# Hand-synchronised five-engine kernel for a pre-norm GNN layer plus two Chebyshev convolutions, with fp32r hi/lo splits and software-pipelined panel epilogues

A Trainium2 kernel in raw Bass, reviewed for correctness before it was run.

## The reference

~~~python
import numpy as np
import jax
import jax.numpy as jnp
def _softmax(x, axis=-1):
    return jax.nn.softmax(x, axis=axis)
def _gelu(x):
    return jax.nn.gelu(x, approximate=True)
def _silu(x):
    return jax.nn.silu(x)
def _sigmoid(x):
    return jax.nn.sigmoid(x)
def _layernorm(x, axis=-1, eps=1e-05):
    m = jnp.mean(x, axis=axis, keepdims=True)
    v = jnp.var(x, axis=axis, keepdims=True)
    return (x - m) / jnp.sqrt(v + eps)
def _scatter_add(tgt, idx, src, axis=0):
    return tgt.at[idx].add(src)
def _segment_sum(src, seg, n):
    return jax.ops.segment_sum(src, seg, n)
kernel_name = 'mk_adj_preln_d2_adj_r2_030b0f'
def setup_inputs(seed: int=0):
    np.random.seed(seed)
    _w = jnp.asarray
    def _rec_inputs():
        import jax
        import jax.numpy as jnp
        _gk = jax.random.key(seed)
        x = -0.0005207 + 1.001 * jax.random.normal(jax.random.fold_in(_gk, 1), (4096, 128), jnp.float32)
        _a = jax.random.bernoulli(jax.random.fold_in(_gk, 2), 0.000488281, (4096, 4096))
        _a = jnp.logical_or(_a, jnp.swapaxes(_a, -1, -2))
        _a = jnp.logical_or(_a, jnp.eye(4096, dtype=bool))
        _af = _a.astype(jnp.float32)
        _af = _af * jax.random.uniform(jax.random.fold_in(_gk, 3), (4096, 4096), jnp.float32, 0.05, 1)
        adj = _af
        return (x, adj)
    x, adj = _rec_inputs()
    def _L0_gnn_setup():
        import jax, jax.numpy as jnp
        import numpy as np
        IN_DIM = 128
        OUT_DIM = 128
        N = 8192
        key = jax.random.key(seed)
        k_x, k_adj, k_w, k_b = jax.random.split(key, 4)
        x = jax.random.normal(k_x, (N, IN_DIM), dtype=jnp.float32)
        adj = jax.random.uniform(k_adj, (N, N), dtype=jnp.float32)
        bound = 1.0 / np.sqrt(2 * IN_DIM)
        W = jax.random.uniform(k_w, (OUT_DIM, 2 * IN_DIM), dtype=jnp.float32, minval=-bound, maxval=bound)
        b = jax.random.uniform(k_b, (OUT_DIM,), dtype=jnp.float32, minval=-bound, maxval=bound)
        return {'x': x, 'adj': adj, 'W': W, 'b': b}
    _L0_gnn_all = _L0_gnn_setup()
    _L0_gnn_in = {k: v for k, v in _L0_gnn_all.items() if k in ('W', 'b')}
    del _L0_gnn_all
    def _L1_gnn_setup():
        import jax, jax.numpy as jnp
        import numpy as np
        N, D_IN, D_HID, D_OUT, K = (5000, 128, 128, 128, 3)
        def cheb_conv(x, L, W, b):
            Tx0 = x
            out = Tx0 @ W[0]
            Tx1 = L @ x
            out = out + Tx1 @ W[1]
            for k in range(2, W.shape[0]):
                Tx2 = 2.0 * (L @ Tx1) - Tx0
                out = out + Tx2 @ W[k]
                Tx0, Tx1 = (Tx1, Tx2)
            return out + b
        key = jax.random.key(seed)
        ks = jax.random.split(key, 4)
        x = jax.random.normal(ks[0], (N, D_IN), dtype=jnp.float32)
        L = jax.random.normal(ks[1], (N, N), dtype=jnp.float32) / jnp.sqrt(jnp.float32(N))
        W0 = jax.random.normal(ks[2], (K, D_IN, D_HID), dtype=jnp.float32) / jnp.sqrt(jnp.float32(D_IN))
        b0 = jnp.zeros((D_HID,), dtype=jnp.float32)
        W1 = jax.random.normal(ks[3], (K, D_HID, D_OUT), dtype=jnp.float32) / jnp.sqrt(jnp.float32(D_HID))
        b1 = jnp.zeros((D_OUT,), dtype=jnp.float32)
        return {'x': x, 'L': L, 'W0': W0, 'b0': b0, 'W1': W1, 'b1': b1}
    _L1_gnn_all = _L1_gnn_setup()
    _L1_gnn_in = {k: v for k, v in _L1_gnn_all.items() if k in ('W0', 'b0', 'W1', 'b1')}
    del _L1_gnn_all
    return {'x': x, 'adj': adj, 'L0_gnn_W': _L0_gnn_in['W'], 'L0_gnn_b': _L0_gnn_in['b'], 'L1_gnn_W0': _L1_gnn_in['W0'], 'L1_gnn_b0': _L1_gnn_in['b0'], 'L1_gnn_W1': _L1_gnn_in['W1'], 'L1_gnn_b1': _L1_gnn_in['b1']}
def reference(x, adj, L0_gnn_W, L0_gnn_b, L1_gnn_W0, L1_gnn_b0, L1_gnn_W1, L1_gnn_b1):
    import jax
    import jax.numpy as jnp
    def _L0_gnn_ref(x, adj, W, b):
        import jax, jax.numpy as jnp
        import numpy as np
        IN_DIM = 128
        OUT_DIM = 128
        N = 8192
        h_N = jnp.matmul(adj, x)
        h_cat = jnp.concatenate([x, h_N], axis=-1)
        out = jnp.maximum(jnp.einsum('nd,od->no', h_cat, W) + b, 0.0)
        return out
    def _L1_gnn_ref(x, L, W0, b0, W1, b1):
        import jax, jax.numpy as jnp
        import numpy as np
        N, D_IN, D_HID, D_OUT, K = (5000, 128, 128, 128, 3)
        def cheb_conv(x, L, W, b):
            Tx0 = x
            out = Tx0 @ W[0]
            Tx1 = L @ x
            out = out + Tx1 @ W[1]
            for k in range(2, W.shape[0]):
                Tx2 = 2.0 * (L @ Tx1) - Tx0
                out = out + Tx2 @ W[k]
                Tx0, Tx1 = (Tx1, Tx2)
            return out + b
        h = jax.nn.elu(cheb_conv(x, L, W0, b0))
        h = jax.nn.elu(cheb_conv(h, L, W1, b1))
        return h
    h = jnp.maximum(_layernorm(x, axis=-1), 0.0)
    x = x + _L0_gnn_ref(h, adj, L0_gnn_W, L0_gnn_b)
    h = jnp.maximum(_layernorm(x, axis=-1), 0.0)
    x = x + _L1_gnn_ref(h, adj, L1_gnn_W0, L1_gnn_b0, L1_gnn_W1, L1_gnn_b1)
    return x
_drawn_inputs = setup_inputs
def setup_inputs(seed=0):
    import zlib
    import numpy as np
    out = dict(_drawn_inputs(seed))
    spreads = {'L1_gnn_b0': (0.0, 0.649), 'L1_gnn_b1': (0.0, 0.8)}
    factors = {}
    for name, (base, spread) in spreads.items():
        noise = np.random.default_rng([zlib.crc32(name.encode()), seed]).standard_normal(out[name].shape)
        drawn = base * np.exp(spread * noise) if base else spread * noise
        out[name] = jnp.asarray(drawn.astype(out[name].dtype))
    for name, factor in factors.items():
        out[name] = (out[name] * factor).astype(out[name].dtype)
    return out
~~~

## The kernel

A first version; none has passed the check yet.

The kernel runs five adjacency products over 4096 nodes. It streams transposed adjacency tiles, keeps one tile per panel resident in SBUF, and splits every operand into an fp32r high part and low part, so that three fast matmuls replace one fp32 matmul. The Chebyshev recurrence is folded into the weights W0−W2, W1 and 2·W2, and each convolution needs two products. While the PE works on one panel, the epilogue of the previous panel (layer norm, the middle step, ELU or the final residual) is spread over the sixteen tile slots. All ordering is by hand-counted semaphores.

~~~python
from contextlib import ExitStack
import concourse.bass as bass
from concourse import mybir
F32 = mybir.dt.float32
F32R = mybir.dt.float32r
ALU = mybir.AluOpType
ACT = mybir.ActivationFunctionType
P = 128
N = 4096
BLOCKS = N // P
PANEL = 1024
PANELS = N // PANEL
TILE = 2 * PANEL
TILES = BLOCKS // 2
KEPT = TILES - 1
GROUP = 512
GROUPS = N // GROUP
RAW_SLOTS = 3
SPLIT_SLOTS = 2
EPS = 1e-5
AFTER = ["LN", "MID", "ELU", "MID", "LAST"]
W_SELF, W_NEIGH = 0, 1
W_ZERO = {0: 2, 1: 5}
W_ONE = {0: 3, 1: 6}
W_TWO = {0: 4, 1: 7}
WEIGHTS = 8
def pair_place(product, panel, g, again=0):
    if product < 0:
        return 2 * panel + g
    if product == 0:
        return GROUPS + 4 * panel + 2 * again + g
    return 3 * GROUPS + GROUPS * (product - 1) + 2 * panel + g
def build(nc, x, adj_tiles, w0t, w1, w2, b0, b1, b2, out):
    with ExitStack() as ctx:
        def sb(name, shape, dt=F32):
            return ctx.enter_context(nc.sbuf_tensor(name, shape, dt))
        def sem(name):
            return ctx.enter_context(nc.semaphore(name))
        s_hi = [sb(f"s_hi{i}", [P, N], F32R) for i in range(2)]
        s_lo = [sb(f"s_lo{i}", [P, N], F32R) for i in range(2)]
        rest = sb("rest", [P, N])
        xres = sb("xres", [P, N])
        raw = sb("raw", [P, RAW_SLOTS, TILE])
        kept = sb("kept", [P, PANELS * TILE])
        a_hi = sb("a_hi", [P, SPLIT_SLOTS, TILE], F32R)
        a_lo = sb("a_lo", [P, SPLIT_SLOTS, TILE], F32R)
        w_hi = sb("w_hi", [P, WEIGHTS, P], F32R)
        w_lo = sb("w_lo", [P, WEIGHTS, P], F32R)
        pair_hi = sb("pair_hi", [P, GROUP], F32R)
        pair_lo = sb("pair_lo", [P, GROUP], F32R)
        pre = sb("pre", [P, GROUP])
        expo = sb("expo", [P, GROUP])
        act_out = sb("act_out", [P, GROUP])
        ident = sb("ident", [P, P])
        bias0 = sb("bias0", [P, P])
        bias_col = sb("bias_col", [P, 2])
        eps = sb("eps", [P, 1])
        stats = sb("stats", [P, BLOCKS, 6])
        meanvar = sb("meanvar", [P, BLOCKS, 2])
        std = sb("std", [P, BLOCKS])
        rstd = sb("rstd", [P, BLOCKS])
        shift = sb("shift", [P, BLOCKS])
        sums = ctx.enter_context(nc.psum_tensor("sums", [P, 2 * PANEL], F32))
        small_a = [ctx.enter_context(nc.psum_tensor(f"small_a{i}", [P, GROUP], F32)) for i in range(2)]
        small_b = [ctx.enter_context(nc.psum_tensor(f"small_b{i}", [P, GROUP], F32)) for i in range(2)]
        x_loaded = [sem(f"x_loaded{i}") for i in range(4)]
        w_loaded = sem("w_loaded")
        bias_loaded = sem("bias_loaded")
        raw_loaded = [sem(f"raw_loaded{i}") for i in range(RAW_SLOTS)]
        kept_loaded = sem("kept_loaded")
        zeros_ready = sem("zeros_ready")
        ident_ready = sem("ident_ready")
        eps_ready = sem("eps_ready")
        w_sub = sem("w_sub")
        w_made = sem("w_made")
        w_hi_ready = sem("w_hi_ready")
        w_lo_ready = sem("w_lo_ready")
        hi_ready = sem("hi_ready")
        lo_ready = sem("lo_ready")
        tile_used = sem("tile_used")
        pair_hi_ready = sem("pair_hi_ready")
        pair_lo_ready = sem("pair_lo_ready")
        pair_used = sem("pair_used")
        stat_hi_ready = sem("stat_hi_ready")
        stat_lo_ready = sem("stat_lo_ready")
        rest_ready = sem("rest_ready")
        pre_ready = sem("pre_ready")
        res_ready = sem("res_ready")
        stats_ready = sem("stats_ready")
        meanvar_ready = sem("meanvar_ready")
        std_ready = sem("std_ready")
        rstd_ready = sem("rstd_ready")
        shift_ready = sem("shift_ready")
        neg_ready = sem("neg_ready")
        expo_ready = sem("expo_ready")
        norm_ready = sem("norm_ready")
        elu_ready = sem("elu_ready")
        turned = sem("turned")
        out_ready = sem("out_ready")
        stored = sem("stored")
        def tiles(product, panel, t):
            return (product * PANELS + panel) * TILES + t + 1
        def stat(product, k):
            return (product + 1) * GROUPS + k + 1
        rest_count = stat
        def norms(product, k):
            return (product + 1) * GROUPS + k + 1
        def elus(product, k):
            return (GROUPS if product == 4 else 0) + k + 1
        def turns(product, k):
            return {-1: 0, 0: 1, 2: 2, 4: 3}[product] * GROUPS + k + 1
        def cols(panel, g):
            return bass.ds(panel * PANEL + g * GROUP, GROUP)
        def sum_cols(panel, g):
            return bass.ds((panel % 2) * PANEL + g * GROUP, GROUP)
        def blk(b):
            return slice(b * P, (b + 1) * P)
        def kept_cols(panel):
            return bass.ds(panel * TILE, TILE)
        def conv(product):
            return 0 if product < 3 else 1
        block = ctx.enter_context(nc.Block())
        @block.sync
        def _(sp):
            def load(product, panel, t):
                if t >= RAW_SLOTS:
                    sp.wait_ge(lo_ready, tiles(product, panel, t - RAW_SLOTS))
                elif not (product == 0 and isinstance(panel, int)):
                    sp.wait_ge(lo_ready, tiles(product, panel - 1, t - RAW_SLOTS + KEPT))
                sp.dma_start(raw[:, t % RAW_SLOTS, :], adj_tiles[bass.ds(panel * TILES + t, 1), :, :]
                             ).then_inc(raw_loaded[t % RAW_SLOTS], 16)
            def load_kept(panel):
                if not isinstance(panel, int):
                    sp.wait_ge(kept_loaded, 16 * panel)
                sp.dma_start(kept[:, kept_cols(panel)], adj_tiles[bass.ds(panel * TILES + KEPT, 1), :, :]
                             ).then_inc(kept_loaded, 16)
            def store(panel):
                sp.wait_ge(out_ready, 2 * panel + 2)
                sp.dma_start(out[:, bass.ds(panel * PANEL, PANEL)],
                             xres[:, bass.ds(panel * PANEL, PANEL)]).then_inc(stored, 16)
            def panel_loads(product, panel, storing=False):
                for t in range(KEPT):
                    load(product, panel, t)
                    if storing and t == KEPT - 1:
                        store(panel - 1)
                if product == 0:
                    load_kept(panel)
            for i in range(4):
                sp.dma_start(xres[:, i * PANEL:(i + 1) * PANEL],
                             x[:, i * PANEL:(i + 1) * PANEL]).then_inc(x_loaded[i], 16)
            for product in range(5):
                panel_loads(product, 0)
                with sp.Fori(1, PANELS) as panel:
                    panel_loads(product, panel, storing=product == 4)
            store(PANELS - 1)
            sp.wait_ge(stored, 16 * PANELS)
        @block.gpsimd
        def _(pool):
            nc.gpsimd.memset(eps[:], EPS).then_inc(eps_ready, 1)
            nc.gpsimd.memset(ident[:], 0.0).then_inc(zeros_ready, 1)
            pool.wait_ge(zeros_ready, 1)
            nc.gpsimd.affine_select(out=ident[:], in_=ident[:], compare_op=ALU.not_equal, fill=1.0,
                                    base=0, pattern=[[-1, P]], channel_multiplier=1
                                    ).then_inc(ident_ready, 1)
        @block.scalar
        def _(act):
            def split_hi(product, panel, t):
                if t == KEPT:
                    if product == 0:
                        act.wait_ge(kept_loaded, 16 * (panel + 1))
                    src = kept[:, kept_cols(panel)]
                else:
                    act.wait_ge(raw_loaded[t % RAW_SLOTS],
                                16 * ((product * PANELS + panel) * (KEPT // RAW_SLOTS) + t // RAW_SLOTS + 1))
                    src = raw[:, t % RAW_SLOTS, :]
                if not (product == 0 and isinstance(panel, int) and t < SPLIT_SLOTS):
                    act.wait_ge(tile_used, tiles(product, panel, t - SPLIT_SLOTS))
                nc.scalar.activation(a_hi[:, t % SPLIT_SLOTS, :], src, ACT.Copy).then_inc(hi_ready, 1)
            def sums_to_pair(product, panel, g):
                act.wait_ge(tile_used, tiles(product, panel, TILES - 1))
                act.wait_ge(pair_used, pair_place(product, panel, g))
                nc.scalar.activation(pair_hi[:], sums[:, sum_cols(panel, g)], ACT.Copy).then_inc(pair_hi_ready, 1)
            def norm_std(product, k, where):
                act.wait_ge(meanvar_ready, 1 if product < 0 else k + 2)
                if product < 0:
                    act.wait_ge(eps_ready, 1)
                nc.scalar.activation(std[:, where], meanvar[:, where, 1], ACT.Sqrt,
                                     bias=eps[:]).then_inc(std_ready, 1)
            def norm_apply(product, panel, g, first):
                k = 2 * panel + g
                act.wait_ge(shift_ready, 1 if product < 0 else k + 2)
                if not (product < 0 and k == 0):
                    act.wait_ge(turned, norms(product, k - 1))
                    act.wait_ge(stat_lo_ready, stat(product, k - 1))
                for b in range(4):
                    last = nc.scalar.activation(act_out[:, blk(b)],
                                                xres[:, bass.ds(panel * PANEL + (4 * g + b) * P, P)], ACT.Relu,
                                                bias=shift[:, first + b:first + b + 1],
                                                scale=rstd[:, first + b:first + b + 1])
                last.then_inc(norm_ready, 1)
                act.wait_ge(norm_ready, norms(product, k))
                nc.scalar.activation(s_hi[(product + 1) % 2][:, cols(panel, g)], act_out[:],
                                     ACT.Copy).then_inc(stat_hi_ready, 1)
            def turned_to_pair(product, panel, g):
                k = 2 * panel + g
                act.wait_ge(turned, turns(product, k))
                act.wait_ge(pair_used, pair_place(product, panel, g, 1))
                nc.scalar.activation(pair_hi[:], small_a[g][:], ACT.Copy).then_inc(pair_hi_ready, 1)
            def rest_from_product(product, panel, g):
                act.wait_ge(pair_used, pair_place(product, panel, g, 1) + 1)
                if product == 0:
                    act.wait_ge(bias_loaded, 48)
                c = 0 if product == 0 else 1
                nc.scalar.activation(rest[:, cols(panel, g)], small_b[g][:], ACT.Identity,
                                     bias=bias_col[:, c:c + 1]).then_inc(rest_ready, 1)
            def after(product, panel, slot):
                kind = AFTER[product]
                for g in range(2):
                    k = 2 * panel + g
                    if kind == "LN":
                        s = slot - 1 - 2 * g
                        if s == 0:
                            sums_to_pair(product, panel, g)
                        if s == 3:
                            norm_std(product, k, slice(4 * g, 4 * g + 4))
                        if s == 5:
                            norm_apply(product, panel, g, 4 * g)
                        if s == 7:
                            turned_to_pair(product, panel, g)
                        if s == 9:
                            rest_from_product(product, panel, g)
                    if kind == "MID":
                        s = slot - 1 - 2 * g
                        if s == 0:
                            sums_to_pair(product, panel, g)
                        if s == 2:
                            act.wait_ge(pair_used, pair_place(product, panel, g) + 1)
                            nc.scalar.activation(s_hi[(product + 1) % 2][:, cols(panel, g)], small_a[g][:],
                                                 ACT.Copy).then_inc(stat_hi_ready, 1)
                    if kind in ("ELU", "LAST"):
                        s = slot - 1 - 3 * g
                        if s == 1:
                            n = elus(product, k)
                            act.wait_ge(pre_ready, GROUPS + n)
                            if not (product == 2 and isinstance(panel, int) and k == 0):
                                act.wait_ge(elu_ready, n - 1)
                            nc.scalar.activation(expo[:], pre[:], ACT.Relu, scale=-1.0).then_inc(neg_ready, 1)
                            act.wait_ge(neg_ready, n)
                            nc.scalar.activation(expo[:], expo[:], ACT.Exp, scale=-1.0).then_inc(expo_ready, 1)
                    if kind == "ELU":
                        if s == 3:
                            act.wait_ge(turned, turns(product, k))
                            nc.scalar.activation(s_hi[(product + 1) % 2][:, cols(panel, g)], small_a[g][:],
                                                 ACT.Copy).then_inc(stat_hi_ready, 1)
                            act.wait_ge(pair_used, pair_place(product, panel, g))
                            nc.scalar.activation(pair_hi[:], act_out[:], ACT.Copy).then_inc(pair_hi_ready, 1)
                        if s == 5:
                            rest_from_product(product, panel, g)
            act.dma_start(rest[:, 0:2 * P], w0t).then_inc(w_loaded, 16)
            act.dma_start(rest[:, 2 * P:5 * P], w1).then_inc(w_loaded, 16)
            act.dma_start(rest[:, 5 * P:8 * P], w2).then_inc(w_loaded, 16)
            act.dma_start(bias0[:], b0).then_inc(bias_loaded, 16)
            act.dma_start(bias_col[:, 0:1], b1).then_inc(bias_loaded, 16)
            act.dma_start(bias_col[:, 1:2], b2).then_inc(bias_loaded, 16)
            act.wait_ge(w_made, 1)
            nc.scalar.activation(w_hi[:, :, :], rest[:, 0:WEIGHTS * P].rearrange("p (w n) -> p w n", n=P),
                                 ACT.Copy).then_inc(w_hi_ready, 1)
            norm_std(-1, 0, slice(0, BLOCKS))
            for t in range(TILES):
                if t % 2 == 0:
                    norm_apply(-1, t // 4, t // 2 % 2, 2 * t)
                split_hi(0, 0, t)
                if t % 2 == 1:
                    turned_to_pair(-1, t // 4, t // 2 % 2)
            for product in range(5):
                if product:
                    for t in range(TILES):
                        split_hi(product, 0, t)
                        after(product - 1, PANELS - 1, t)
                with act.Fori(1, PANELS) as panel:
                    for t in range(TILES):
                        split_hi(product, panel, t)
                        after(product, panel - 1, t)
            for t in range(TILES):
                after(4, PANELS - 1, t)
        @block.vector
        def _(dve):
            def split_lo(product, panel, t):
                dve.wait_ge(hi_ready, tiles(product, panel, t))
                src = kept[:, kept_cols(panel)] if t == KEPT else raw[:, t % RAW_SLOTS, :]
                nc.vector.tensor_tensor(a_lo[:, t % SPLIT_SLOTS, :], src,
                                        a_hi[:, t % SPLIT_SLOTS, :].bitcast(F32), ALU.subtract).then_inc(lo_ready, 1)
            def pair_low(product, panel, g, src, again=0):
                dve.wait_ge(pair_hi_ready, pair_place(product, panel, g, again) + 1)
                nc.vector.tensor_tensor(pair_lo[:], src, pair_hi[:].bitcast(F32),
                                        ALU.subtract).then_inc(pair_lo_ready, 1)
            def stat_low(product, panel, g, src):
                dve.wait_ge(stat_hi_ready, stat(product, 2 * panel + g))
                buf = (product + 1) % 2
                nc.vector.tensor_tensor(s_lo[buf][:, cols(panel, g)], src,
                                        s_hi[buf][:, cols(panel, g)].bitcast(F32),
                                        ALU.subtract).then_inc(stat_lo_ready, 1)
            def norm_scale(product, k, n, where):
                dve.wait_ge(std_ready, n)
                nc.vector.reciprocal(rstd[:, where], std[:, where]).then_inc(rstd_ready, 1)
                dve.wait_ge(rstd_ready, n)
                nc.vector.scalar_tensor_tensor(out=shift[:, where], in0=meanvar[:, where, 0], scalar=-1.0,
                                               in1=rstd[:, where], op0=ALU.mult, op1=ALU.mult
                                               ).then_inc(shift_ready, 1)
            def rest_opening(k):
                dve.wait_ge(pair_used, k + 1)
                if k == 0:
                    dve.wait_ge(bias_loaded, 48)
                for b in range(4):
                    last = nc.vector.tensor_tensor(rest[:, k * GROUP + b * P:k * GROUP + (b + 1) * P],
                                                   small_b[k % 2][:, blk(b)], bias0[:], ALU.add)
                last.then_inc(rest_ready, 1)
            def after(product, panel, slot):
                kind = AFTER[product]
                for g in range(2):
                    k = 2 * panel + g
                    if kind == "LN":
                        s = slot - 1 - 2 * g
                        if s == 0:
                            pair_low(product, panel, g, sums[:, sum_cols(panel, g)])
                        if s == 2:
                            dve.wait_ge(pair_used, pair_place(product, panel, g) + 1)
                            dve.wait_ge(rest_ready, rest_count(-1, k))
                            nc.vector.tensor_tensor(pre[:], small_a[g][:], rest[:, cols(panel, g)],
                                                    ALU.add).then_inc(pre_ready, 1)
                            dve.wait_ge(pre_ready, k + 1)
                            nc.vector.scalar_tensor_tensor(out=xres[:, cols(panel, g)], in0=pre[:], scalar=0.0,
                                                           in1=xres[:, cols(panel, g)], op0=ALU.max,
                                                           op1=ALU.add).then_inc(res_ready, 1)
                        if s == 3:
                            dve.wait_ge(res_ready, k + 1)
                            for b in range(4):
                                last = nc.vector.bn_stats(stats[:, 4 * g + b, :],
                                                          xres[:, bass.ds(panel * PANEL + (4 * g + b) * P, P)])
                            last.then_inc(stats_ready, 1)
                            dve.wait_ge(stats_ready, k + 2)
                            for b in range(4):
                                last = nc.vector.bn_aggr(meanvar[:, 4 * g + b, :], stats[:, 4 * g + b, :])
                            last.then_inc(meanvar_ready, 1)
                        if s == 4:
                            norm_scale(product, k, k + 2, slice(4 * g, 4 * g + 4))
                        if s == 5:
                            stat_low(product, panel, g, act_out[:])
                        if s == 7:
                            pair_low(product, panel, g, small_a[g][:], 1)
                    if kind == "MID":
                        s = slot - 1 - 2 * g
                        if s == 0:
                            pair_low(product, panel, g, sums[:, sum_cols(panel, g)])
                        if s == 2:
                            stat_low(product, panel, g, small_a[g][:])
                        if s == 3:
                            dve.wait_ge(rest_ready, rest_count(product - 1, k))
                            dve.wait_ge(pair_used, pair_place(product, panel, g) + 1)
                            nc.vector.tensor_tensor(rest[:, cols(panel, g)], small_b[g][:], rest[:, cols(panel, g)],
                                                    ALU.add).then_inc(rest_ready, 1)
                    if kind in ("ELU", "LAST"):
                        s = slot - 1 - 3 * g
                        n = elus(product, k)
                        if s == 0:
                            dve.wait_ge(tile_used, tiles(product, panel, TILES - 1))
                            dve.wait_ge(rest_ready, rest_count(product - 1, k))
                            nc.vector.tensor_tensor(pre[:], sums[:, sum_cols(panel, g)], rest[:, cols(panel, g)],
                                                    ALU.add).then_inc(pre_ready, 1)
                        if s == 2:
                            dve.wait_ge(expo_ready, n)
                            dve.wait_ge(turned, turns(product, k) - 1)
                            dve.wait_ge(pair_hi_ready, pair_place(min(product, 3), panel, g)
                                        if product == 2 else pair_place(3, PANELS - 1, 1) + 1)
                            nc.vector.scalar_tensor_tensor(out=act_out[:], in0=expo[:], scalar=1.0, in1=pre[:],
                                                           op0=ALU.subtract, op1=ALU.max).then_inc(elu_ready, 1)
                    if kind == "ELU" and s == 3:
                        stat_low(product, panel, g, small_a[g][:])
                        pair_low(product, panel, g, act_out[:])
                    if kind == "LAST" and s == 4:
                        dve.wait_ge(turned, turns(product, k))
                        nc.vector.tensor_tensor(xres[:, cols(panel, g)], small_a[g][:], xres[:, cols(panel, g)],
                                                ALU.add).then_inc(out_ready, 1)
            for i in range(BLOCKS):
                if i % 8 == 0:
                    dve.wait_ge(x_loaded[i // 8], 16)
                last = nc.vector.bn_stats(stats[:, i, :], xres[:, i * P:(i + 1) * P])
            last.then_inc(stats_ready, 1)
            dve.wait_ge(stats_ready, 1)
            for i in range(BLOCKS):
                last = nc.vector.bn_aggr(meanvar[:, i, :], stats[:, i, :])
            last.then_inc(meanvar_ready, 1)
            dve.wait_ge(w_loaded, 48)
            raw_w = rest[:, 0:WEIGHTS * P].rearrange("p (w n) -> p w n", n=P)
            for c in range(2):
                last = nc.vector.tensor_tensor(raw_w[:, W_ZERO[c], :], raw_w[:, W_ZERO[c], :],
                                               raw_w[:, W_TWO[c], :], ALU.subtract)
            last.then_inc(w_sub, 1)
            dve.wait_ge(w_sub, 1)
            for c in range(2):
                last = nc.vector.tensor_scalar(raw_w[:, W_TWO[c], :], raw_w[:, W_TWO[c], :], 2.0, None, ALU.mult)
            last.then_inc(w_made, 1)
            norm_scale(-1, 0, 1, slice(0, BLOCKS))
            dve.wait_ge(w_hi_ready, 1)
            nc.vector.tensor_tensor(w_lo[:, :, :], raw_w, w_hi[:, :, :].bitcast(F32),
                                    ALU.subtract).then_inc(w_lo_ready, 1)
            for t in range(TILES):
                if t % 2 == 0:
                    stat_low(-1, t // 4, t // 2 % 2, act_out[:])
                split_lo(0, 0, t)
                if t % 2 == 1:
                    if t >= 3:
                        rest_opening(t // 2 - 1)
                    pair_low(-1, t // 4, t // 2 % 2, small_a[t // 2 % 2][:])
            rest_opening(GROUPS - 1)
            for product in range(5):
                if product:
                    for t in range(TILES):
                        split_lo(product, 0, t)
                        after(product - 1, PANELS - 1, t)
                with dve.Fori(1, PANELS) as panel:
                    for t in range(TILES):
                        split_lo(product, panel, t)
                        after(product, panel - 1, t)
            for t in range(TILES):
                after(4, PANELS - 1, t)
        @block.tensor
        def _(pe):
            def multiply(product, panel, t):
                buf = product % 2
                if isinstance(panel, int):
                    pe.wait_ge(stat_lo_ready, stat(product - 1, t // 2))
                slot = t % SPLIT_SLOTS
                def part(weights, moving, jj, start=False, stop=False):
                    j = 2 * t + jj
                    for g in range(2):
                        last = nc.tensor.matmul(sums[:, sum_cols(panel, g)], weights[:, blk(j)],
                                                moving[:, slot, jj * PANEL + g * GROUP:jj * PANEL + (g + 1) * GROUP],
                                                start=start, stop=stop)
                    return last
                pe.wait_ge(hi_ready, tiles(product, panel, t))
                for jj in range(2):
                    part(s_hi[buf], a_hi, jj, start=(t == 0 and jj == 0))
                    part(s_lo[buf], a_hi, jj)
                pe.wait_ge(lo_ready, tiles(product, panel, t))
                for jj in range(2):
                    last = part(s_hi[buf], a_lo, jj, stop=(t == TILES - 1 and jj == 1))
                last.then_inc(tile_used, 1)
            def pair_rows(dst, w):
                for b in range(4):
                    nc.tensor.matmul(dst[:, blk(b)], pair_hi[:, blk(b)], w_hi[:, w, :], start=True, stop=False)
                    nc.tensor.matmul(dst[:, blk(b)], pair_lo[:, blk(b)], w_hi[:, w, :], start=False, stop=False)
                    last = nc.tensor.matmul(dst[:, blk(b)], pair_hi[:, blk(b)], w_lo[:, w, :], start=False, stop=True)
                return last
            def pair_columns(dst, w):
                nc.tensor.matmul(dst[:], w_hi[:, w, :], pair_hi[:], start=True, stop=False)
                nc.tensor.matmul(dst[:], w_lo[:, w, :], pair_hi[:], start=False, stop=False)
                return nc.tensor.matmul(dst[:], w_hi[:, w, :], pair_lo[:], start=False, stop=True)
            def turn(dst):
                for b in range(4):
                    last = nc.tensor.transpose(dst[:, blk(b)], act_out[:, blk(b)], ident[:])
                last.then_inc(turned, 1)
            def after(product, panel, slot):
                kind = AFTER[product]
                for g in range(2):
                    k = 2 * panel + g
                    if kind == "LN":
                        s = slot - 1 - 2 * g
                        if s == 0:
                            pe.wait_ge(pair_lo_ready, pair_place(product, panel, g) + 1)
                            pair_rows(small_a[g], W_NEIGH).then_inc(pair_used, 1)
                        if s == 6:
                            pe.wait_ge(norm_ready, norms(product, k))
                            pe.wait_ge(pre_ready, k + 1)
                            turn(small_a[g])
                        if s == 7:
                            pe.wait_ge(pair_lo_ready, pair_place(product, panel, g, 1) + 1)
                            pe.wait_ge(rest_ready, rest_count(product, k) - 2)
                            pair_columns(small_b[g], W_ZERO[0]).then_inc(pair_used, 1)
                    if kind == "MID":
                        s = slot - 1 - 2 * g
                        if s == 0:
                            pe.wait_ge(pair_lo_ready, pair_place(product, panel, g) + 1)
                            pe.wait_ge(stat_lo_ready, stat(product, k) - 2)
                            pe.wait_ge(rest_ready, rest_count(product, k) - 2)
                            pair_rows(small_a[g], W_TWO[conv(product)])
                            pair_columns(small_b[g], W_ONE[conv(product)]).then_inc(pair_used, 1)
                    if kind in ("ELU", "LAST"):
                        s = slot - 1 - 3 * g
                        if s == 2:
                            pe.wait_ge(elu_ready, elus(product, k))
                            if product == 2:
                                pe.wait_ge(stat_lo_ready, stat(product, k) - 2)
                            turn(small_a[g])
                    if kind == "ELU" and s == 3:
                        pe.wait_ge(pair_lo_ready, pair_place(product, panel, g) + 1)
                        pe.wait_ge(rest_ready, rest_count(product, k) - 2)
                        pair_columns(small_b[g], W_ZERO[1]).then_inc(pair_used, 1)
            pe.wait_ge(ident_ready, 1)
            for t in range(TILES):
                k = t // 2
                if t % 2 == 0:
                    pe.wait_ge(norm_ready, k + 1)
                    if k >= 2:
                        pe.wait_ge(pair_lo_ready, k - 1)
                    turn(small_a[k % 2])
                multiply(0, 0, t)
                if t % 2 == 1:
                    if k == 0:
                        pe.wait_ge(w_lo_ready, 1)
                    pe.wait_ge(pair_lo_ready, k + 1)
                    if k >= 2:
                        pe.wait_ge(rest_ready, k - 1)
                    pair_rows(small_b[k % 2], W_SELF).then_inc(pair_used, 1)
            for product in range(5):
                if product:
                    for t in range(TILES):
                        multiply(product, 0, t)
                        after(product - 1, PANELS - 1, t)
                with pe.Fori(1, PANELS) as panel:
                    for t in range(TILES):
                        multiply(product, panel, t)
                        after(product, panel - 1, t)
            for t in range(TILES):
                after(4, PANELS - 1, t)
def kernel(**inputs):
    import numpy as np
    import concourse.bacc as bacc
    from concourse import mybir as mb
    from concourse.bass_utils import run_bass_kernel_spmd
    a = {k: np.asarray(v) for k, v in inputs.items()}
    def rows(m):
        return np.ascontiguousarray(m.reshape(-1, P, P).transpose(1, 0, 2).reshape(P, -1))
    tiles = a["adj"].reshape(PANELS, PANEL, TILES, 2, P).transpose(0, 2, 4, 3, 1)
    arrays = {
        "x": rows(a["x"]),
        "adj_tiles": np.ascontiguousarray(tiles).reshape(PANELS * TILES, P, TILE),
        "w0t": rows(a["L0_gnn_W"].T),
        "w1": rows(a["L1_gnn_W0"].reshape(-1, P)),
        "w2": rows(a["L1_gnn_W1"].reshape(-1, P)),
        "b0": np.ascontiguousarray(np.broadcast_to(a["L0_gnn_b"], (P, P))),
        "b1": a["L1_gnn_b0"].reshape(P, 1),
        "b2": a["L1_gnn_b1"].reshape(P, 1),
    }
    nc = bacc.Bacc("TRN2", target_bir_lowering=False, num_devices=1)
    args = [nc.dram_tensor(f"in_{k}", v.shape, mb.dt.from_np(v.dtype), kind="ExternalInput").ap()
            for k, v in arrays.items()]
    out = nc.dram_tensor("out", (P, N), F32, kind="ExternalOutput").ap()
    build(nc, *args, out)
    r = run_bass_kernel_spmd(nc, [{f"in_{k}": v for k, v in arrays.items()}], core_ids=[0])
    got = r.results[0]["out"]
    return np.ascontiguousarray(got.reshape(P, BLOCKS, P).transpose(1, 0, 2)).reshape(N, P)
~~~

## The check

The check is the build for the chip, then a run in the instruction-level simulator with its race detector on. The run must end, and the outputs must be finite and agree with the reference within bounds. The ways it can end:

A. it passes
B. a data race: two accesses to the same memory (SBUF, PSUM or DRAM) that nothing orders, a PSUM bank conflict among them
C. a semaphore race: a wait that different increments can meet, or an increment or clear that is not ordered with a wait and can change what the wait sees
D. deadlock or hang: instructions wait on each other for ever, whether the build finds the cycle, the simulator stops, or the run times out
E. NaN or inf turns up in an output or on the way
F. wrong values: finite, but they differ from the reference by more than the check allows
G. a read of memory that was never written or still holds another tile's data, or an access out of bounds
H. the build refuses the kernel: no space, an operand or instruction that the hardware rules do not allow, or a check of the builder such as low-precision accumulation
I. the chip stops the program with an error

## The review, before the run

**Space.** SBUF per partition comes to 209,344 bytes: the four state halves take 64 KiB, `kept` 32, `raw` 24, the adjacency splits 32, `rest` and `xres` 32, and the remainder is small. The Trainium skill (SBUF — State Buffer) gives about 208 KiB usable, so it fits with about 3.4 KiB spare. PSUM is exactly eight banks: four for `sums` and one for each `small_*` tensor.

**Adjacency stream.** Fifteen streamed tiles over three slots give five loads per slot per panel. That matches the wait `16 * ((product * PANELS + panel) * 5 + t // 3 + 1)`. Reuse of a slot waits on `lo_ready` of tile t−3, or of t+12 in the previous panel, which is the slot's true last user. `kept_loaded` is serialised by SP's own wait, so no partial count can satisfy ACT.

**Split slots.** ACT waits for `tile_used` of t−2. DVE writes `a_lo` only after `hi_ready`, so it inherits that order. PE raises `tile_used` after both waits.

**`sums`.** Panels alternate halves. Before panel p+2 restarts a half, PE has waited on `pair_lo_ready` (LN, MID) or `elu_ready` (ELU, LAST) for both groups of panel p. Each 512-column group is its own bank and has one `start`. `pair_rows` opens four groups in one bank, but one after another. By the zero-region rule in the Trainium skill (PSUM — Partial Sum Buffer), finished columns keep their data.

**`pair_hi` / `pair_lo`.** Uses number 8, 16, 8, 8 and 8, for 48 in all. In LN the order by slot is g0 at 1, g1 at 3, g0 again at 8 and g1 again at 10. This agrees with `4 * panel + 2 * again + g`. The product 4 wait, `pair_place(3, PANELS - 1, 1) + 1`, is 48.

**`small_a`.** The LN transpose waits `pre_ready >= k+1`, after DVE has read the projection. MID and ELU wait on the `stat_lo_ready` of k−2. LAST has no such wait, but `multiply(4, 0, t)` has already required all eight groups. Later LAST groups follow `elu_ready`, which DVE raises after the earlier `xres` add.

**`small_b` and `rest_ready`.** Both DVE and ACT increment this semaphore, so it needs care. The stages give 8 each: DVE, ACT, DVE, ACT, DVE. ACT's sixteenth increment is at product 1, panel 0, slot 12. DVE's seventeenth follows `hi_ready` of the next panel. The other hand-overs are ordered through `meanvar_ready`, `pre_ready` and `hi_ready` in the same way. `rest_count(product, k) - 2` always names the previous reader of the same bank.

**State buffers.** Product p reads buffer p%2 and its epilogue fills the other. For panel 3, groups 6 and 7 are written in the next product's panel 0. LN finishes them at slots 6 and 8, MID at 3 and 5, and ELU at 4 and 7. PE needs them at slots 12 and 14, so there is no cycle.

**`act_out`, `expo`.** Rewrites wait for `turned`, `stat_lo_ready`, `pair_hi_ready` or `elu_ready` as needed. The totals are 32 turns and 16 ELUs. For k=0 of product 2 inside the loop, the `elu_ready` wait evaluates to 0, which is harmless.

**Same-engine reads.** The Trainium skill (VectorE: DVE Perf Modes) says a same-engine read-after-write needs a semaphore. `pre_ready`, `res_ready`, `stats_ready`, `rstd_ready`, `norm_ready` and `neg_ready` supply it.

**Least trust.** In LAST, `pre` is read by the ELU of g0 at slot 3 and rewritten for g1 at slot 4, with only `split_lo(4)` between. In ELU a chain through `turned` and `stat_hi_ready` covers this; in LAST only DVE program order does. It is write-after-read on one in-order engine and cross-engine readers are finished through `expo_ready`, so it should hold unless the detector is strict.

**Layout and numerics.** The adjacency transpose, `w0t` slots, row and column projections and output unpacking agree with the reference. ELU as `max(exp(min(x,0))−1, x)` is right. The dropped lo·lo term is negligible. Every DVE instruction has at most one PSUM input. Weights parked in `rest` are consumed before `rest_opening(0)`.

**Builder risks.** The `[1, P, TILE]` to `[P, TILE]` DMAs, `panel % 2` offsets and register-valued waits are unproven here.

A 0.63, B 0.11, C 0.03, D 0.04, E 0.01, F 0.05, G 0.02, H 0.10, I 0.01

Forecast: A

## The result

The version failed with a data race.

~~~text
RaceCondition: Single-core race (core 0)
WRITE(pre) without proper synchronization with prior op READ(pre) which is DVE instruction #597, but this WRITE is only synchronized with DVE instructions through #595.
Prior Instruction I-3545 : DVE TensorScalarPtr wait:S[pair_hi_ready]>=48 out=[dt.float32@act_out_set:[[512, 128], [1, 512]]] in=[dt.float32@expo_set:[[512, 128], [1, 512]], 1, dt.float32@pre_set:[[512, 128], [1, 512]]] op0=AluOpType.subtract reverse0=False op1=AluOpType.max reverse1=False apply_transpose=False is_tensor_scalar_addr=False is_scalar_tensor_tensor=True is_tensor_tensor_scan=False negate_second_output=False  update:S[elu_ready]++1
Current Instruction I-3554 : DVE TensorTensor out=[dt.float32@pre_set:[[512, 128], [1, 512]]] in=[dt.float32@sums_set:R[DVE_tmp_3559][[2048, 128], [1, 512]], dt.float32@rest_set:R[DVE_tmp_3565][[4096, 128], [1, 512]]] op=AluOpType.add  update:S[pre_ready]++1
~~~

## The repair

A later version passed the same check. Against the failing version:

~~~diff
--- before.py
+++ after.py
@@ -106,7 +106,9 @@
         def norms(product, k):
             return (product + 1) * GROUPS + k + 1
         def elus(product, k):
-            return (GROUPS if product == 4 else 0) + k + 1
+            return 1 + (GROUPS if product == 4 else 0) + k + 1
+        def residuals(k):
+            return 1 + k + 1
         def turns(product, k):
             return {-1: 0, 0: 1, 2: 2, 4: 3}[product] * GROUPS + k + 1
         def cols(panel, g):
@@ -157,6 +159,8 @@
         @block.gpsimd
         def _(pool):
             nc.gpsimd.memset(eps[:], EPS).then_inc(eps_ready, 1)
+            nc.gpsimd.memset(expo[:], 0.0).then_inc(elu_ready, 1)
+            nc.gpsimd.memset(pre[:], 0.0).then_inc(res_ready, 1)
             nc.gpsimd.memset(ident[:], 0.0).then_inc(zeros_ready, 1)
             pool.wait_ge(zeros_ready, 1)
             nc.gpsimd.affine_select(out=ident[:], in_=ident[:], compare_op=ALU.not_equal, fill=1.0,
@@ -221,13 +225,13 @@
                         s = slot - 1 - 2 * g
                         if s == 0:
                             sums_to_pair(product, panel, g)
-                        if s == 3:
+                        if s == 5:
                             norm_std(product, k, slice(4 * g, 4 * g + 4))
-                        if s == 5:
+                        if s == 6:
                             norm_apply(product, panel, g, 4 * g)
-                        if s == 7:
+                        if s == 8:
                             turned_to_pair(product, panel, g)
-                        if s == 9:
+                        if s == 10:
                             rest_from_product(product, panel, g)
                     if kind == "MID":
                         s = slot - 1 - 2 * g
@@ -241,11 +245,10 @@
                         s = slot - 1 - 3 * g
                         if s == 1:
                             n = elus(product, k)
-                            act.wait_ge(pre_ready, GROUPS + n)
-                            if not (product == 2 and isinstance(panel, int) and k == 0):
-                                act.wait_ge(elu_ready, n - 1)
+                            act.wait_ge(pre_ready, GROUPS + n - 1)
+                            act.wait_ge(elu_ready, n - 1)
                             nc.scalar.activation(expo[:], pre[:], ACT.Relu, scale=-1.0).then_inc(neg_ready, 1)
-                            act.wait_ge(neg_ready, n)
+                            act.wait_ge(neg_ready, n - 1)
                             nc.scalar.activation(expo[:], expo[:], ACT.Exp, scale=-1.0).then_inc(expo_ready, 1)
                     if kind == "ELU":
                         if s == 3:
@@ -315,6 +318,14 @@
                     last = nc.vector.tensor_tensor(rest[:, k * GROUP + b * P:k * GROUP + (b + 1) * P],
                                                    small_b[k % 2][:, blk(b)], bias0[:], ALU.add)
                 last.then_inc(rest_ready, 1)
+            def ahead(product, panel, slot):
+                for g in range(2):
+                    k = 2 * panel + g
+                    s = slot - 1 - 2 * g
+                    if AFTER[product] == "LN" and s == 3:
+                        dve.wait_ge(res_ready, residuals(k))
+                    if AFTER[product] == "LN" and s == 4:
+                        dve.wait_ge(stats_ready, k + 2)
             def after(product, panel, slot):
                 kind = AFTER[product]
                 for g in range(2):
@@ -326,6 +337,7 @@
                         if s == 2:
                             dve.wait_ge(pair_used, pair_place(product, panel, g) + 1)
                             dve.wait_ge(rest_ready, rest_count(-1, k))
+                            dve.wait_ge(res_ready, residuals(k) - 1)
                             nc.vector.tensor_tensor(pre[:], small_a[g][:], rest[:, cols(panel, g)],
                                                     ALU.add).then_inc(pre_ready, 1)
                             dve.wait_ge(pre_ready, k + 1)
@@ -333,20 +345,19 @@
                                                            in1=xres[:, cols(panel, g)], op0=ALU.max,
                                                            op1=ALU.add).then_inc(res_ready, 1)
                         if s == 3:
-                            dve.wait_ge(res_ready, k + 1)
                             for b in range(4):
                                 last = nc.vector.bn_stats(stats[:, 4 * g + b, :],
                                                           xres[:, bass.ds(panel * PANEL + (4 * g + b) * P, P)])
                             last.then_inc(stats_ready, 1)
-                            dve.wait_ge(stats_ready, k + 2)
+                        if s == 4:
                             for b in range(4):
                                 last = nc.vector.bn_aggr(meanvar[:, 4 * g + b, :], stats[:, 4 * g + b, :])
                             last.then_inc(meanvar_ready, 1)
-                        if s == 4:
+                        if s == 5:
                             norm_scale(product, k, k + 2, slice(4 * g, 4 * g + 4))
-                        if s == 5:
+                        if s == 6:
                             stat_low(product, panel, g, act_out[:])
-                        if s == 7:
+                        if s == 8:
                             pair_low(product, panel, g, small_a[g][:], 1)
                     if kind == "MID":
                         s = slot - 1 - 2 * g
@@ -365,10 +376,11 @@
                         if s == 0:
                             dve.wait_ge(tile_used, tiles(product, panel, TILES - 1))
                             dve.wait_ge(rest_ready, rest_count(product - 1, k))
+                            dve.wait_ge(elu_ready, n - 1)
                             nc.vector.tensor_tensor(pre[:], sums[:, sum_cols(panel, g)], rest[:, cols(panel, g)],
                                                     ALU.add).then_inc(pre_ready, 1)
                         if s == 2:
-                            dve.wait_ge(expo_ready, n)
+                            dve.wait_ge(expo_ready, n - 1)
                             dve.wait_ge(turned, turns(product, k) - 1)
                             dve.wait_ge(pair_hi_ready, pair_place(min(product, 3), panel, g)
                                         if product == 2 else pair_place(3, PANELS - 1, 1) + 1)
@@ -416,10 +428,12 @@
             for product in range(5):
                 if product:
                     for t in range(TILES):
+                        ahead(product - 1, PANELS - 1, t)
                         split_lo(product, 0, t)
                         after(product - 1, PANELS - 1, t)
                 with dve.Fori(1, PANELS) as panel:
                     for t in range(TILES):
+                        ahead(product, panel - 1, t)
                         split_lo(product, panel, t)
                         after(product, panel - 1, t)
             for t in range(TILES):
@@ -473,7 +487,7 @@
                             pe.wait_ge(norm_ready, norms(product, k))
                             pe.wait_ge(pre_ready, k + 1)
                             turn(small_a[g])
-                        if s == 7:
+                        if s == 8:
                             pe.wait_ge(pair_lo_ready, pair_place(product, panel, g, 1) + 1)
                             pe.wait_ge(rest_ready, rest_count(product, k) - 2)
                             pair_columns(small_b[g], W_ZERO[0]).then_inc(pair_used, 1)
~~~

## Which parts matter

Each of these was run through the same check:

- the repair without its part at lines 341 to 349 (from `dve.wait_ge(stats_ready, k + 2)`) of the failing version: passed the check
- only the part of the repair at lines 109 to 160 (from `return (GROUPS if product == 4 else 0) + k + 1`) of the failing version: failed with a data race ("RaceCondition: Single-core race (core 0) / READ(xres) without proper synchronization with prior op WRITE(xres) which is DVE instruction #142, but this READ is only synchronized with DVE instructions through #141. / Prior Instruction I-2631 : DVE TensorScalarPtr out=[dt.float32@xres_set:R[DVE_tmp_2629][[4096, 128], [1, 512]]] in=[dt.float32@pre_set:[[512, 128], [1, 512]], 0, dt.float32@xres_set:R[DVE_tmp_2629][[4096, 128], [1, 512]]] op0=AluOpType.max reverse0=False op1=AluOpType.add reverse1=False apply_transpose=False is_tensor_scalar_addr=False is_scal")
- only the part of the repair at lines 224 to 248 (from `if s == 3:`) of the failing version: failed with a data race ("RaceCondition: Single-core race (core 0) / READ(pre) without proper synchronization with prior op WRITE(pre) which is DVE instruction #410, but this READ is only synchronized with DVE instructions through #408. / Prior Instruction I-3099 : DVE TensorTensor out=[dt.float32@pre_set:[[512, 128], [1, 512]]] in=[dt.float32@sums_set:R[DVE_tmp_3106][[2048, 128], [1, 512]], dt.float32@rest_set:R[DVE_tmp_3112][[4096, 128], [1, 512]]] op=AluOpType.add  update:S[pre_ready]++1")
- only the part of the repair at lines 341 to 349 (from `dve.wait_ge(stats_ready, k + 2)`) of the failing version: deadlocked ("DeadlockException: Deadlock detected! / simulate(): machine quiescent with 35 timeline(s) still parked — deadlock: /   core 0 I-1270: parked on SemWait { wait: SyncWait { sync_type: semaphore, id: 129, ant_name: Some("meanvar_ready"), wait_mode: sem_ge_reg, wait_value: None, wait_reg: Some("Activation_tmp_1267") }, receive_overhead_ns: 8 }")
- only the part of the repair at lines 368 to 371 (from `nc.vector.tensor_tensor(pre[:], sums[:, sum_cols(panel, g)], rest[:, c`) of the failing version: failed with a data race ("RaceCondition: Single-core race (core 0) / READ(pre) without proper synchronization with prior op WRITE(pre) which is DVE instruction #658, but this READ is only synchronized with DVE instructions through #657. / Prior Instruction I-3644 : DVE TensorTensor wait:S[elu_ready]>=14 out=[dt.float32@pre_set:[[512, 128], [1, 512]]] in=[dt.float32@sums_set+1024:[[2048, 128], [1, 512]], dt.float32@rest_set+3072:[[4096, 128], [1, 512]]] op=AluOpType.add  update:S[pre_ready]++1")
- the repair without its part at lines 224 to 248 (from `if s == 3:`) of the failing version: deadlocked ("DeadlockException: Deadlock detected! / simulate(): machine quiescent with 35 timeline(s) still parked — deadlock: /   core 0 I-1272: parked on SemWait { wait: SyncWait { sync_type: semaphore, id: 129, ant_name: Some("meanvar_ready"), wait_mode: sem_ge_reg, wait_value: None, wait_reg: Some("Activation_tmp_1269") }, receive_overhead_ns: 8 }")

## Why

**The fault.** `pre` is one buffer shared by both groups of a panel. In the LAST epilogue, `s = slot - 1 - 3 * g` puts the ELU of g0, which reads `pre`, at slot 3 (s == 2). It puts the write of `pre` for g1 at slot 4 (s == 0). That write waits only on `tile_used` for the finished panel and on `rest_ready` for product 3, and both counts are old. Nothing between the two waits for `elu_ready`. The wait that would cover it, `dve.wait_ge(turned, turns(product, k))` for g0, comes at slot 5.

**The numbers.**
- DVE issues 71 instructions before the opening tiles, and 135 in total after `rest_opening(GROUPS - 1)`.
- The four LN epilogue panels add 4 × 46 (319). MID adds 4 × 22 (407), ELU 4 × 24 (503) and the second MID 4 × 22 (591).
- In the first trip of product 4's loop, `split_lo(0)` is #592, `split_lo(1)` #593 and g0's `pre` write #594. Then come `split_lo(2)` #595, `split_lo(3)` #596, g0's ELU #597, `split_lo(4)` #598 and g1's `pre` write #599.

The same count places #142 and #410 from the part runs correctly. Among the ELU instructions, the wait `pair_hi_ready>=48` belongs to LAST alone.

`split_lo(4)` waits for `hi_ready` of tile 4. ACT's `split_hi` of tile 4 waits for `tile_used` of tile 2, which PE raises after `lo_ready` of tile 2, which is #595. That is the tool's "only synchronized with DVE instructions through #595".

Product 2 escapes. At slot 4, g0's `stat_low` runs before g1's write and waits on `stat_hi_ready`, which follows `turned` and `elu_ready`. From g1 to the next trip, LAST is covered by g1's `turned` wait at slot 8.

**The cure.** It is `dve.wait_ge(elu_ready, n - 1)` before the `pre` write. In the repair's numbering, n − 1 for group k of product 4 is k + 9: one memset, eight ELUs of product 2 and k earlier ELUs of product 4. The write therefore waits for the completion of the read, which is real ordering and not a way round the check.

The part at lines 368 to 371 alone supports this. DVE passed #599 and ran on to a race on #658. That is the drain's first `pre` write, k = 6, where n − 1 in the old numbering is 14, as printed. The new race comes from the other line of that part: `dve.wait_ge(expo_ready, n - 1)` is one too low without the renumbering. The reader is not printed; by the code it is the ELU, which in the drain has no `split_lo` to order it behind ACT.

**The rest.** The new `elus`, the two memsets and the changed ACT waits shift the counts by one, so that n − 1 is never 0. They must travel together:
- The memsets and the new `elus` without the rest let `dve.wait_ge(res_ready, k + 1)` pass before the `xres` write #142.
- The ACT change alone lowers the `pre_ready` wait by one, and the race on #410 follows.

The LN slot moves and `ahead` do not concern this race. The repair without lines 341 to 349 passed. Moving the DVE side alone deadlocks. ACT's order is `norm_std` at slot 4, then `split_hi(5)`; DVE's is `split_lo(5)`, then `bn_aggr` at slot 5. ACT waits for `meanvar_ready`, which DVE raises only after `hi_ready` of tile 5, which ACT has yet to raise. The repair without lines 224 to 248 stops on the same semaphore.

**Smallest repair (not run):** add only `dve.wait_ge(elu_ready, n - 1)` at s == 0, keeping the old numbering and `dve.wait_ge(expo_ready, n)`. No run shows the repair without lines 368 to 371.

## On a chip

Nothing shown settles whether a chip would be harmed. The Trainium skill (VectorE: DVE Perf Modes) measures stale data for a read after a write on the same engine with no semaphore, and says one intervening op removes it; it gives no measurement for a write after a read. By the code, `split_lo(4)` stands between the two in the loop, while in the drain they are adjacent.

## The review in hindsight

The review named the exact place, with the right slots and the right intervening instruction, and still forecast A with B at 0.11. The step that went wrong is "It is write-after-read on one in-order engine and cross-engine readers are finished through `expo_ready`, so it should hold unless the detector is strict." Program order was taken as ordering without checking it against a check that runs a race detector. The paragraph just before had said that same-engine reads after writes need a semaphore.

The code showed the answer before any run. It puts a DVE wait on DVE's own `pre_ready`, `res_ready`, `stats_ready` and `rstd_ready`. ACT also guards its rewrite of `expo` with `act.wait_ge(elu_ready, n - 1)`, and the DVE rewrite of `pre` has no matching wait. Following `hi_ready` of tile 4 back through `tile_used` of tile 2 ends at `split_lo(2)`, two DVE instructions short of the ELU. The review's own remark that product 2 has a chain and LAST has none was the finding.

## What to carry to other kernels

In hand-synchronised code, check every reuse of a single buffer for a semaphore path from the last reader's completion to the next writer, even when both run on the same engine; here the race detector did not accept DVE program order between a read and a later write. When two epilogues share a buffer and one drops a stage, re-trace the chain that the dropped stage supplied. Trace incidental waits back to the instruction they really cover, and treat the drain separately because it lacks the main loop's waits. When a semaphore gains an initial increment, renumber every wait on it, and correct for the shift in every wait on another semaphore that shares its counting function, in the same change.
